# A change to a kernel

A Trainium2 kernel in raw Bass. Each change is traced through the code before it is run; then its result is given, and at the end why.

## The inputs

From the reference program:

~~~python
kernel_name = 'mk_flamingo_gated_d4_seqx_r8_16d327'
~~~

The reference program's inputs, by name, type and shape:

~~~text
x: float32 [4, 512, 128]
ctx_1024: float32 [4, 77, 128]
mask_SxS2_bk0: bool [512, 77]
mask_BxS2_ik0: int32 [4, 77]
mask_BxS2_if1: int32 [4, 77]
g_xattn: float32 [4]
g_ffn: float32 [4]
L0_xattn_Wq: float32 [128, 128]
L0_xattn_bq: float32 [128]
L0_xattn_Wk: float32 [128, 128]
L0_xattn_bk: float32 [128]
L0_xattn_Wv: float32 [128, 128]
L0_xattn_bv: float32 [128]
L0_xattn_Wo: float32 [128, 128]
L0_xattn_bo: float32 [128]
L0_ffn_Win: float32 [128, 64]
L0_ffn_bin_: float32 [64]
L0_ffn_W1: float32 [64, 16]
L0_ffn_b1: float32 [64, 16]
L0_ffn_W2: float32 [64, 16]
L0_ffn_b2: float32 [64]
L0_ffn_Wout: float32 [64, 128]
L0_ffn_bout: float32 [128]
L1_xattn_Wq: float32 [128, 128]
L1_xattn_bq: float32 [128]
L1_xattn_Wk: float32 [128, 128]
L1_xattn_bk: float32 [128]
L1_xattn_Wv: float32 [128, 128]
L1_xattn_bv: float32 [128]
L1_xattn_Wo: float32 [128, 128]
L1_xattn_bo: float32 [128]
L1_xattn_w1: float32 [64, 3]
L1_xattn_b1: float32 [64]
L1_xattn_w2: float32 [64, 64]
L1_xattn_b2: float32 [64]
L1_xattn_w3: float32 [1, 64]
L1_xattn_b3: float32 [1]
L1_ffn_router_w: float32 [128, 4]
L1_ffn_router_b: float32 [4]
L1_ffn_w1: float32 [4, 128, 512]
L1_ffn_w3: float32 [4, 128, 512]
L1_ffn_w2: float32 [4, 512, 128]
L2_xattn_Wq: float32 [128, 128]
L2_xattn_bq: float32 [128]
L2_xattn_Wk: float32 [128, 128]
L2_xattn_bk: float32 [128]
L2_xattn_Wv: float32 [128, 128]
L2_xattn_bv: float32 [128]
L2_xattn_Wo: float32 [128, 128]
L2_xattn_bo: float32 [128]
L2_ffn_gate_w: float32 [8, 128]
L2_ffn_rms_w: float32 [128]
L2_ffn_W1: float32 [8, 352, 128]
L2_ffn_W2: float32 [8, 352, 128]
L2_ffn_W3: float32 [8, 128, 352]
L3_xattn_W: float32 [128, 128]
L3_xattn_diagonal: float32 [128]
L3_ffn_W_experts: float32 [8, 128, 128]
L3_ffn_b_experts: float32 [8, 128]
L3_ffn_W_router: float32 [8, 128]
L3_ffn_b_router: float32 [8]
~~~

## The kernel

This version passes the check below. Parts that the changes do not touch are left out, as marked.

~~~python
import math
from contextlib import ExitStack
from itertools import chain
import concourse.bass as bass
from concourse import mybir
F32 = mybir.dt.float32
F32R = mybir.dt.float32r
BF16 = mybir.dt.bfloat16
ALU = mybir.AluOpType
ACT = mybir.ActivationFunctionType
AX = mybir.AxisListType
P = 128
T = 4
N = P * T
B = 4
STREAMS = 4
SIDES = 2
S2 = 77
S2E = S2 + S2 % 2
H = 16
HD = 8
G = 4
J = H // G
ROOT = float(HD) ** -0.5
OFF = float(2.0 ** 100)
PAD = -3.0e38
LOG_T_MIN, LOG_T_MAX = math.log(0.1), math.log(10.0)
LN_EPS = 1e-5
RMS_EPS = 1e-6
LAYERS = 4
ATTENTIONS = 3 * STREAMS
LAG = 2
# ... lines 33 to 37 left out
EMAX = 8
QK = 96
LG = 16
M0, I0 = 64, 16
C0 = M0 * I0 // P
def kind(u):
    half, i = u
    if half == "A" and i >= ATTENTIONS:
        return "F3" if (i - ATTENTIONS) % 2 else "A3"
    return half + str(i // STREAMS)
def stream(u):
    half, i = u
    return (i - ATTENTIONS) // 2 if half == "A" and i >= ATTENTIONS else i % STREAMS
def side(u):
    return SIDES if u[0] == "A" else u[1] % SIDES
def source(u):
    half, i = u
    if half == "F":
        return ("A", i)
    if i >= ATTENTIONS:
        return ("A", i - 1) if kind(u) == "F3" else ("F", ATTENTIONS - STREAMS + stream(u))
    return ("F", i - STREAMS) if i >= STREAMS else None
def merged(a, f):
    out, done = [], {"A": 0.0, "F": 0.0}
    todo = {"A": [w / sum(a) for w in a], "F": [w / sum(f) for w in f]}
    while todo["A"] or todo["F"]:
        half = "A" if not todo["F"] or (todo["A"] and done["A"] <= done["F"]) else "F"
        done[half] += todo[half].pop(0)
        out.append(half)
    return out
def pieces(width):
    return [(o, min(P, width - o)) for o in range(0, width, P)]
class Signal:
    def __init__(self, sem, seen, counts, name):
        self.sem, self.counts = sem, counts.setdefault(name, {})
        self.seen, self.total = seen.get(name, {}), 0
    def up(self, *key, by=1):
        self.total += by
        self.counts[key] = self.total
        return (self.sem, by)
    def at(self, *key):
        return (self.sem, self.seen[key] if self.seen else 1)
def build(nc, a, out, seen, counts):
    with ExitStack() as ctx:
        sems = []
        def sb(name, shape, dt=F32):
            return ctx.enter_context(nc.sbuf_tensor(name, shape, dt))
        def sig(name):
            s = ctx.enter_context(nc.semaphore(name))
            sems.append(s)
            return Signal(s, seen, counts, name)
        bank = [ctx.enter_context(nc.psum_tensor(f"bank{i}", [P, 512], F32)) for i in range(8)]
# ... lines 90 to 129 left out
        m3_w = [sb(f"m3_w_{part}", [P, MOE3 * P], F32R) for part in ("hi", "lo")]
        m3_b = sb("m3_b", [MOE3, P])
        mask_q = sb("mask_q", [P, T, S2], BF16)
        mask_k = sb("mask_k", [S2, N], BF16)
        KT = sb("KT", [QK + H, H, S2], F32R)
        VP = sb("VP", [S2, H, 32])
# ... lines 136 to 144 left out
        with ExitStack() as pro:
            def tmp(name, shape, dt=F32):
                return pro.enter_context(nc.sbuf_tensor(name, shape, dt))
# ... lines 148 to 165 left out
            NCH = MOE2 * F2 // P
# ... lines 167 to 190 left out
            def grouped(load, items):
                row, width = [], 0
                for src, dst in items:
                    k = src.shape[0]
                    if row and (width + k > 512):
                        groups.append((load, row))
                        row, width = [], 0
                    row.append((src, dst, width))
                    width += k
                groups.append((load, row))
            def split_parts(load, nat, w, count=NCH):
                grouped(load, [(nat[:, c, :], [part[:, c * P:(c + 1) * P] for part in w]) for c in range(count)])
                return list(range(len(groups) - -(-count // 4), len(groups)))
# ... lines 204 to 218 left out
            def kept(i):
                return (keptA if i % 2 and i not in split else keptD).at(i)
            block = pro.enter_context(nc.Block())
            @block.sync
            def _(sp):
# ... lines 224 to 258 left out
                sp.dma_start(m3_rb[:], a["L3_ffn_b_router"].rearrange("(o n) -> o n", o=1)).then_inc(*landed["small"].up(by=16))
                sp.dma_start(m3_b[:], a["L3_ffn_b_experts"]).then_inc(*landed["small"].up("all", by=16))
                xv = a["x"].rearrange("s (p t) d -> s p t d", t=T)
                for b in range(STREAMS):
# ... lines 263 to 339 left out
            def _(dve):
# ... lines 341 to 343 left out
                dve.wait_ge(*folded.at("mask8"))
                dve.tensor_scalar(mf[:], mf[:], -1.0, OFF, ALU.add, ALU.mult).then_inc(*folded.up("mask"))
                dve.wait_ge(*folded.at("mask"))
                dve.tensor_copy(mask_q[:], mf[:])
# ... lines 348 to 350 left out
                dve.wait_ge(*const.at("quad"))
                dve.tensor_reduce(hmask[:], quad[:].rearrange("p q j -> p j q"), AX.X, ALU.add)
                for i, (_, row) in enumerate(groups):
                    if i == first_turn:
# ... lines 355 to 358 left out
                    if i == first_turn:
# ... lines 360 to 365 left out
                        dve.wait_ge(*folded.at("binw"))
                        dve.tensor_tensor(nat_f0[:, 3, :], nat_f0[:, 3, :], nat_f0[:, 1, :], ALU.add).then_inc(*folded.up("b1"))
                    if i == m2_last:
                        dve.wait_ge(*kept(last_turn))
# ... lines 370 to 391 left out
                dve.wait_ge(*turned.at("columns"))
                dve.tensor_tensor(f0_bias[:], bank[0][:, 0:1], f0_bout[:], ALU.add)
                dve.tensor_tensor(bo_f[:].rearrange("o l n -> o (l n)"), bank[2][0:2, 0:3 * P], bo_f[:].rearrange("o l n -> o (l n)"), ALU.add) \
                    .then_inc(*folded.up("bo_whole"))
                dve.wait_ge(*folded.at("bo_whole"))
# ... lines 397 to 402 left out
                dve.scalar_tensor_tensor(out=bo[:], in0=bo_p[:, 1], scalar=ident[0:2, 1:2], in1=bo_p[:, 0],
                                         op0=ALU.mult, op1=ALU.add)
                dve.wait_ge(*landed["rows"].at("all"))
                dve.memset(x2p[:, :, S2:S2E].bitcast(F32), 0.0)
                for b in range(STREAMS):
# ... lines 408 to 413 left out
                    dve.tensor_scalar(mk[b][:, 1:2], mk[b][:, 0:1], 0.0, None, ALU.not_equal)
                    dve.tensor_scalar(mk[b][:, 3:4], mk[b][:, 3:4], -1.0, 1.0e4, ALU.add, ALU.mult)
                    dve.tensor_scalar(mr_f[:, 0, :], mr_f[:, 0, :], 0.0, None, ALU.not_equal).then_inc(*masks_ready.up("kept", b))
                    dve.wait_ge(*masks_ready.at("kept", b))
                    dve.tensor_scalar(mk[b][:, 2:3], mk[b][:, 1:2], -1.0, OFF, ALU.add, ALU.mult)
                    dve.tensor_scalar(mr[b][:, 0, 0:S2], mr_f[:, 0, :], -1.0, OFF, ALU.add, ALU.mult)
                    dve.memset(mr[b][:, :, S2:S2E], 0.0)
                    dve.tensor_scalar(mr[b][:, 1, 0:S2], mr_f[:, 1, :], -1.0, 1.0e4, ALU.add, ALU.mult) \
                        .then_inc(*masks_ready.up("all", b))
                for f, s in enumerate((ROOT / (N * S2), -ROOT / N, 1.0 / (N * (S2 - 1)))):
# ... lines 424 to 451 left out
def main(nc, a, out, v):
    ctx, sb, sig, bank = v["ctx"], v["sb"], v["sig"], v["bank"]
# ... lines 454 to 463 left out
    KT, VP, lg, pk = (v[n] for n in ("KT", "VP", "lg", "pk"))
    m1_w1, m1_w3, m1_w2, m2_w1, m2_w2, m2_w3, m2_rms, m3_w, m3_b = (v[n] for n in (
        "m1_w1", "m1_w3", "m1_w2", "m2_w1", "m2_w2", "m2_w3", "m2_rms", "m3_w", "m3_b"))
    def two(name, shape, dt=F32):
        return [sb(f"{name}{s}", shape, dt) for s in range(SIDES)]
    def three(name, shape, dt=F32):
        return [sb(f"{name}{s}", shape, dt) for s in range(SIDES + 1)]
    def each(name, shape, dt=F32):
        return [sb(f"{name}{b}", shape, dt) for b in range(STREAMS)]
# ... lines 473 to 486 left out
    xf_lo = [q[:, 1, :] for q in parts] + [Qs[:, 2, :]]
    gT = xfa[0:MOE3, :]
    nm = sb("nm", [P, T, H])
    ksum = sb("ksum", [P, G])
# ... lines 491 to 499 left out
    NPT = 5
    PTs = sb("PTs", [P, NPT, N])
    PT = [PTs[:, i, :] for i in range(NPT)]
# ... lines 503 to 513 left out
    Z = sb("Z", [P, 2, T, H])
# ... lines 515 to 519 left out
    (ctx_turned, ctx_ready, row_stats, mean_var, rstd_ready, x_normal,
     x_turned, xf_ready, xf_high, xf_low, x_done) = (sig(n) for n in (
        "ctx_turned ctx_ready row_stats mean_var rstd_ready x_normal "
        "x_turned xf_ready xf_high xf_low x_done").split())
    (k_psum, k_high, k_low, keys_ready, v_psum,
     values_ready, q_psum, q_high, q_low) = (sig(n) for n in (
# ... lines 526 to 535 left out
    (logits_psum, logits_vector, logits_less_max, gates_exp, gates_turned,
     gates_ready) = (sig(n) for n in (
        "logits_psum logits_vector logits_less_max gates_exp gates_turned "
        "gates_ready").split())
    rows_weighed, rows_paired, rows_summed = (sig(n) for n in "rows_weighed rows_paired rows_summed".split())
    (chunk_psum, chunk_act, chunk_silu, chunk_ready, ffn_psum,
     oT_ready, result_psum, stored) = (sig(n) for n in (
        "chunk_psum chunk_act chunk_silu chunk_ready ffn_psum "
        "oT_ready result_psum stored").split())
    ov = out.rearrange("s (p t) d -> s p t d", t=T)
    MHA = ("A0", "A1", "A2")
    NS = T * G
# ... lines 548 to 552 left out
    RING = (1, 0, 2, 3)
    TURN = (4, 5)
    EARLY = 6
    XA = {"A3": 2, "F3": 2}
    LATE = 1
    def ends_expert(k, n):
        return n + 1 == len(chunks[k]) or chunks[k][n + 1][0] > chunks[k][n][0]
    E3 = 4
    tiles = [(t, e) for t in range(T) for e in range(0, MOE3, E3)]
    def last_use(w):
        return result_psum.at(w) if kind(w) == "F0" else ffn_psum.at(w, "end")
    def by_dve(n):
        return n % 2 == 1
    def steps_pre(k):
        if k in MHA:
            return S1 + (13 if k == "A1" else 3)
        return {"F0": 5, "A3": 12}.get(k, 11)
    def steps_body(k):
        if k in MHA:
            return H + 1
        return {"A3": 3, "F0": 2 * (C0 + 1), "F3": len(tiles) + 1}.get(k) or 3 * (len(chunks[k]) + LATE)
    def steps_tail(k):
        return 7 if k in MHA else 2 if k == "F0" else 0
    def weights_a(u):
        k = kind(u)
        if k in MHA:
            block, after = (1.8, 0.8) if k == "A1" else (0.5, 0.6)
            pre = [1.0] * S0 + [block] * NS + [after] * (steps_pre(k) - S1)
            tail = [0.6] * steps_tail(k) if u[1] + 1 == ATTENTIONS else [0.5] * (steps_tail(k) + EARLY)
            return pre[EARLY if u[1] else 0:] + [0.75] * steps_body(k) + tail
        return [1.0] * (steps_pre(k) + steps_body(k))
    def steps_f(u):
        return steps_body(kind(u)) + steps_tail(kind(u))
    def weights_f(u):
        k = kind(u)
        if k == "F0":
            return [0.9, 0.9] * (C0 + 1) + [1.0] * steps_tail(k)
        return [0.7, 0.7, 1.1] * len(chunks[k]) + [0.1, 0.1, 1.1] * LATE
    beside = [[i + LAG] for i in range(ATTENTIONS - LAG)] + [[12, 13, 14, 15], [16, 17]]
    def turns():
        yield from "A" * len(weights_a(("A", 0)))
        yield from merged(weights_a(("A", 1)), [1.0] * steps_pre("F0"))
        for i in range(ATTENTIONS):
            yield from merged([w for j in beside[i] for w in weights_a(("A", j))], weights_f(("F", i)))
        for j in (18, 19):
            yield from "A" * len(weights_a(("A", j)))
    ORDER = list(turns())
# ... lines 600 to 616 left out
    UP = ups()
    def run(pre, body, tail):
        def attention():
            ahead = pre(("A", 0))
            for i in range(ATTENTIONS + 2 * STREAMS):
                yield from chain(ahead, body(("A", i)))
                ahead = pre(("A", i + 1))
                for at, _ in enumerate(tail(("A", i))):
                    yield
                    if i + 1 < ATTENTIONS and at < EARLY:
                        next(ahead)
                        yield
# ... lines 629 to 645 left out
    with nc.Block() as block:
        @block.sync
        def _(sp):
            for b in range(STREAMS):
                sp.wait_ge(*x_done.at(("A", ATTENTIONS + 2 * b + 1)))
                sp.dma_start(ov[b], x[b][:]).then_inc(*stored.up(b, by=16))
            sp.wait_ge(*stored.at(STREAMS - 1))
        @block.gpsimd
        def _(pool):
# ... lines 655 to 677 left out
            def body(u):
                for n in range(steps_body(kind(u))):
                    if kind(u) == "F3" and n % 2:
                        t = n // 2
                        y = weighed[t % 2]
                        pool.wait_ge(*rows_weighed.at(u, t))
                        pool.tensor_tensor(y[:, 0:2, :], y[:, 0:2, :], y[:, 2:4, :], ALU.add).then_inc(*rows_paired.up(u, t))
                        pool.wait_ge(*rows_paired.at(u, t))
                        pool.tensor_tensor(y[:, 0, :], y[:, 0, :], y[:, 1, :], ALU.add).then_inc(*rows_summed.up(u, t))
                    yield
            def tail(u):
                for _ in range(steps_tail(kind(u))):
                    yield
            run(pre, body, tail)
        @block.scalar
        def _(act):
            def copy_out(u, g):
                act.wait_ge(*out_psum.at(u, g))
                if g >= 2:
                    act.wait_ge(*out_turned.at(u, g - 2))
                elif g == 0 and u[1]:
                    act.wait_ge(*result_psum.at(("A", u[1] - 1)))
                act.activation(Os[:, g % 2, :], bank[2 + g % 2][:], ACT.Copy).then_inc(*out_kept.up(u, g))
            def pre(u):
                half, s, k, b = u[0], side(u), kind(u), stream(u)
                l = int(k[1])
                def normalized():
                    act.wait_ge(*x_turned.at(u, T - 1))
                    act.activation((xfa if half == "A" else xff[s])[:], bank[XA.get(k, 1) if half == "A" else UP[u, "x"]][:], ACT.Copy, scale=m2_rms[:, 0:1] if k == "F2" else 1.0) \
                        .then_inc(*xf_ready.up(u))
                for i in range(steps_pre(k)):
                    if k in MHA:
# ... lines 710 to 712 left out
                        if i == 3:
# ... lines 714 to 720 left out
                            for g in range(G):
                                act.activation(Ksp[:, g, :].bitcast(F32R), bank[0][0:QK, g * S2:(g + 1) * S2], ACT.Identity,
                                               bias=bcol[0:QK, l, 1, g:g + 1],
                                               accum_out=ksum[0:QK, g:g + 1] if l == 1 else None).then_inc(*k_high.up(u, g))
                        if i == 4:
                            normalized()
                        if Q0 < i <= Q0 + G:
                            g = i - Q0 - 1
                            act.wait_ge(*q_psum.at(u, g))
                            act.activation(Qs[0:QK, g, :], bank[RING[g % 4]][0:QK, :], ACT.Identity, bias=bcol[0:QK, l, 0, g:g + 1],
                                           accum_out=qsum[0:QK, g:g + 1] if l == 1 else None).then_inc(*q_high.up(u, g))
                        if l == 1 and S0 + 2 <= i < S1 + 2:
# ... lines 733 to 739 left out
                            for j in range(0 if by_dve(n) else J):
                                op = act.activation(Eb[:, n % 4, j * S2:(j + 1) * S2],
                                                    bank[RING[(G + n) % 4]][:, j * S2:(j + 1) * S2], ACT.Exp, scale=ROOT,
                                                    bias=nms[:, t, g * J + j:g * J + j + 1],
                                                    accum_out=Z[:, 0, t, g * J + j:g * J + j + 1])
                            op.then_inc(*block_exp.up(u, n))
# ... lines 746 to 749 left out
                        if i == S1 + 6:
                            act.wait_ge(*temp_psum.at(u, 0))
                            act.activation(hid[:, 0, :], bank[0][0:64, 0:H], ACT.Gelu, bias=t_b1[:, 0:1]).then_inc(*temp_scalar.up(u, 0))
                        if i == S1 + 8:
                            act.wait_ge(*temp_psum.at(u, 1))
                            act.activation(hid[:, 1, :], bank[1][0:64, 0:H], ACT.Gelu, bias=t_b2[:, 0:1]).then_inc(*temp_scalar.up(u, 1))
                        if i == S1 + 11:
                            act.wait_ge(*temp_vector.at(u, "clip"))
# ... lines 758 to 770 left out
                    elif k in router:
                        E = router[k][2]
# ... lines 773 to 778 left out
                        if i == 10 and k == "F3":
                            act.wait_ge(*xf_low.at(u))
                            act.wait_ge(*gates_turned.at(u))
                            act.activation(gT, bank[2][0:E, :], ACT.Copy).then_inc(*gates_ready.up(u))
                    yield
            def body(u):
                half, s, k, b = u[0], side(u), kind(u), stream(u)
                l = int(k[1])
                if k in MHA:
                    for h in range(H):
# ... lines 789 to 793 left out
                        act.activation(PT[h % NPT][0:S2, :], bank[h % 2][0:S2, :], ACT.Exp,
                                       scale=invt[:, 2, h:h + 1] if l == 1 else ROOT,
                                       bias=mk[b][:, 2:3] if l == 2 else 0.0).then_inc(*probs_ready.up(u, h))
                        if h % J == 0 and h:
                            copy_out(u, h // J - 1)
# ... lines 799 to 801 left out
                if k == "A3":
                    act.wait_ge(*scores_psum.at(u, 0))
                    act.activation(PT[0][0:S2, :], bank[0][0:S2, :], ACT.Exp, bias=mk[b][:, 3:4]).then_inc(*probs_ready.up(u, 0))
                    yield
                    yield
                    yield
                    return
                def room_in(n):
                    if n >= 3:
                        act.wait_ge(*ffn_psum.at(u, n - 3))
                    elif n == 0 and u[1]:
                        act.wait_ge(*last_use(("F", u[1] - 1)))
                if k == "F0":
                    for c in range(C0):
# ... lines 816 to 818 left out
                        act.activation(hb[c % 3], bank[TURN[c % 2]][:], ACT.Relu, scale=f0_cols[:, 0, c:c + 1],
                                       bias=f0_cols[:, 1, c:c + 1]).then_inc(*chunk_act.up(u, c))
                        yield
                    yield
# ... lines 823 to 833 left out
                if k == "F3":
                    act.wait_ge(*logits_vector.at(u, "whole"))
                    if b:
                        act.wait_ge(*x_done.at(("A", u[1] - 2)))
                    for n, (t, e) in enumerate(tiles):
                        if e:
                            if t >= 2:
                                act.wait_ge(*x_done.at(u, t - 2, "rest"))
                            act.wait_ge(*chunk_psum.at(u, n))
                            for j in range(E3):
                                op = act.activation(weighed[t % 2][:, j, :], bank[n % 2][:, j * P:(j + 1) * P], ACT.Copy,
                                                    scale=gw[s][:, t, e + j:e + j + 1])
# ... lines 846 to 848 left out
            def tail(u):
                k = kind(u)
                for i in range(steps_tail(k)):
# ... lines 852 to 856 left out
                    if k == "F0" and i == 0:
                        act.wait_ge(*ffn_psum.at(u, "end"))
                        act.activation(oT, bank[7][:], ACT.Identity, bias=f0_bias[:, 0:1]) \
                            .then_inc(*oT_ready.up(u))
                    yield
            run(pre, body, tail)
        @block.vector
        def _(dve):
            def divide(u, g):
                dve.wait_ge(*out_turned.at(u, g))
                if g == 0 and u[1]:
                    dve.wait_ge(*att_turned.at(("A", u[1] - 1)))
                turned = bank[2 + g % 2][:].rearrange("p (t j c) -> p t j c", t=T, j=J)
                dve.reciprocal(rden[:, g], turned[:, :, :, HD]).then_inc(*out_divided.up(u, g, "inv"))
                dve.wait_ge(*out_divided.at(u, g, "inv"))
                dve.tensor_tensor(att[:, :, 32 * g:32 * g + 32].rearrange("p t (j d) -> p t j d", d=HD),
                                  turned[:, :, :, 0:HD], rden[:, g].unsqueeze(3).to_broadcast([P, T, J, HD]),
                                  ALU.mult).then_inc(*out_divided.up(u, g))
            def pre(u):
                half, s, k, b = u[0], side(u), kind(u), stream(u)
                l = int(k[1])
                def statistics():
                    if source(u) is None:
                        dve.wait_ge(*in_x[b].at("all"))
                    else:
                        dve.wait_ge(*x_done.at(source(u)))
                    for t in range(T):
                        dve.bn_stats(stats[half][s][:, t, :], x[b][:, t, :]).then_inc(*row_stats.up(u, t))
                    for t in range(T):
                        dve.wait_ge(*row_stats.at(u, t))
                        op = dve.bn_aggr(mv[half][s][:, t, :], stats[half][s][:, t, :])
                    op.then_inc(*mean_var.up(u))
                def normalize():
# ... lines 890 to 896 left out
                    if k == "F2":
                        for t in range(T):
                            dve.wait_ge(*x_normal.at(u, t))
                            dve.scalar_tensor_tensor(out=x[b][:, t, :], in0=xn[:, t, :], scalar=gates_col[:, 1, 2:3],
                                                     in1=x[b][:, t, :], op0=ALU.mult, op1=ALU.add).then_inc(*x_normal.up(u, t, "x"))
                        dve.wait_ge(*rstd_ready.at(u, "rms"))
                        for t in range(T):
# ... lines 904 to 926 left out
                def weigh_experts(E):
                    dve.wait_ge(*gates_exp.at(u))
                    dve.wait_ge(*logits_vector.at(u, "sel"))
                    if k == "F3":
                        dve.tensor_reduce(gs[s][:, 0, :], gw[s][:, :, 0:E], AX.X, ALU.add).then_inc(*logits_vector.up(u, "sum"))
                        dve.wait_ge(*logits_vector.at(u, "sum"))
                    dve.tensor_tensor(gw[s][:, :, 0:E], gw[s][:, :, 0:E], chosen[half][:, :, 0:E], ALU.mult) \
                        .then_inc(*logits_vector.up(u, "kept"))
                    dve.wait_ge(*logits_vector.at(u, "kept"))
                    if k != "F3":
                        dve.tensor_reduce(gs[s][:, 0, :], gw[s][:, :, 0:E], AX.X, ALU.add).then_inc(*logits_vector.up(u, "sum"))
                        dve.wait_ge(*logits_vector.at(u, "sum"))
                    dve.reciprocal(gs[s][:, 1, :], gs[s][:, 0, :]).then_inc(*logits_vector.up(u, "inv"))
# ... lines 940 to 946 left out
                for i in range(steps_pre(k)):
# ... lines 948 to 951 left out
                    if k in MHA:
                        if i == 4:
                            dve.wait_ge(*k_high.at(u, G - 1))
                            for g in range(G):
                                dve.scalar_tensor_tensor(out=Ksp[32:64, g, :], in0=bank[0][32:64, g * S2:(g + 1) * S2],
                                                         scalar=bcol[32:64, l, 1, g:g + 1], in1=Ksp[32:64, g, :],
                                                         op0=ALU.add, op1=ALU.subtract).then_inc(*k_low.up(u, g))
                        if i == 5:
                            dve.wait_ge(*v_psum.at(u))
# ... lines 961 to 969 left out
                        if Q0 + 2 <= i < Q0 + 2 + G:
                            g = i - Q0 - 2
                            dve.wait_ge(*q_high.at(u, g))
                            dve.scalar_tensor_tensor(out=Qs[64:QK, g, :], in0=bank[RING[g % 4]][64:QK, :],
                                                     scalar=bcol[64:QK, l, 0, g:g + 1], in1=Qs[64:QK, g, :].bitcast(F32),
                                                     op0=ALU.add, op1=ALU.subtract).then_inc(*q_low.up(u, g))
                        if S0 < i <= S1:
                            n = i - S0 - 1
# ... lines 978 to 982 left out
                        if l == 1 and S0 + 4 <= i < S1 + 4:
                            n = i - S0 - 4
                            t, g = n // G, n % G
                            if by_dve(n):
                                dve.wait_ge(*block_exp.at(u, n))
                                dve.tensor_reduce(Z[:, 0, t, J * g:J * g + J], Eb[:, n % 4, :].rearrange("p (h k) -> p h k", k=S2),
                                                  AX.X, ALU.add)
                            dve.wait_ge(*block_squared.at(u, n))
                            dve.tensor_reduce(Z[:, 1, t, J * g:J * g + J], Eq[:, n % 4, :].rearrange("p (h k) -> p h k", k=S2),
                                              AX.X, ALU.add).then_inc(*temp_vector.up(u, "sums", n))
                        if l == 1 and S0 < i <= S1:
                            n = i - S0 - 1
# ... lines 995 to 999 left out
                            else:
                                if n >= 4:
                                    dve.wait_ge(*temp_vector.at(u, "sums", n - 4))
                                dve.tensor_tensor(Eb[:, n % 4, :].rearrange("p (h k) -> p h k", k=S2),
                                                  bank[RING[(G + n) % 4]][:, 0:J * S2].rearrange("p (h k) -> p h k", k=S2),
                                                  nm[:, t, J * g:J * g + J].unsqueeze(2).to_broadcast([P, J, S2]), ALU.add) \
                                    .then_inc(*block_less_max.up(u, n))
                        if i == S1 + 4:
                            dve.wait_ge(*temp_vector.at(u, "sums", NS - 1))
                            dve.reciprocal(nms[:], Z[:, 0]).then_inc(*temp_vector.up(u, "inv"))
                            dve.tensor_reduce(feat[:, 1, :], nm[:].rearrange("p t h -> p h t"), AX.X, ALU.add)
                            dve.tensor_tensor(pk[0:QK], qsum[0:QK], ksum[0:QK], ALU.mult).then_inc(*temp_vector.up(u, "pk"))
                            dve.wait_ge(*temp_vector.at(u, "inv"))
# ... lines 1013 to 1020 left out
                            dve.wait_ge(*temp_vector.at(u, "z3"))
                            dve.tensor_reduce(feat[:, 2, :], zt[:].rearrange("p t h -> p h t"), AX.X, ALU.add) \
                                .then_inc(*temp_vector.up(u, "feat"))
                        if i == S1 + 10:
                            dve.wait_ge(*temp_psum.at(u, 2))
                            dve.tensor_scalar(invt[:, 0, :], bank[0][0:S2, 0:H], t_b3[:, 0:1], LOG_T_MIN, ALU.add, ALU.max) \
                                .then_inc(*temp_vector.up(u, "low"))
                            dve.wait_ge(*temp_vector.at(u, "low"))
# ... lines 1029 to 1041 left out
                            dve.tensor_tensor(x2p[:, 1, 0:S2], x2r[:], x2p[:, 0, 0:S2].bitcast(F32), ALU.subtract) \
                                .then_inc(*q_low.up(u, 1))
                        if i == 7:
                            dve.wait_ge(*q_high.at(u, 0))
                            dve.scalar_tensor_tensor(out=x1r[1], in0=bank[0][:], scalar=0.0, in1=x1r[0].bitcast(F32),
                                                     op0=ALU.max, op1=ALU.subtract).then_inc(*x1_parts.up(u, "low"))
                        if i == 9:
                            dve.wait_ge(*block_psum.at(u, 0))
                            dve.tensor_reduce(nm3[:], bank[1][:, 0:T * S2E].rearrange("p (t k) -> p t k", k=S2E)[:, :, 0:S2], AX.X, ALU.max,
                                              negate=True).then_inc(*maxima.up(u, 0))
                    elif k in router:
                        E = router[k][2]
                        if i == 6:
                            two_largest(E)
                            if True:
                                dve.wait_ge(*xf_high.at(u))
                                dve.tensor_tensor(xf_lo[s], xff[s][:], xf_hi[s].bitcast(F32), ALU.subtract).then_inc(*xf_low.up(u))
                        if i == 8:
                            weigh_experts(E)
                    yield
            def body(u):
                half, s, k, b = u[0], side(u), kind(u), stream(u)
                l = int(k[1])
                gate = gates_col[:, 0 if k[0] == "A" else 1, l:l + 1]
                if k in MHA:
                    for h in range(H):
                        if h % J == 3 and h > J:
                            divide(u, h // J - 1)
                        yield
                    yield
                    return
                if k == "A3":
                    yield
                    dve.wait_ge(*out_psum.at(u, 0))
                    for c in (2, 3):
                        op = dve.reciprocal(gs3[:, 0, 2 * (c - 2):2 * (c - 2) + 2],
                                            bank[c][:].rearrange("p (t c) -> p t c", t=2)[:, :, P])
                    op.then_inc(*x3_inverse.up(u, "inv"))
                    dve.wait_ge(*x3_inverse.at(u, "inv"))
                    dve.tensor_scalar(gs3[:, 1, :], gs3[:, 0, :], gate, None, ALU.mult).then_inc(*x3_inverse.up(u, "gate"))
                    yield
                    dve.wait_ge(*x3_inverse.at(u, "gate"))
                    for t in range(T):
                        op = dve.scalar_tensor_tensor(out=x[b][:, t, :], in0=bank[2 + t // 2][:, t % 2 * 256:t % 2 * 256 + P],
                                                      scalar=gs3[:, 1, t:t + 1], in1=x[b][:, t, :],
                                                      op0=ALU.mult, op1=ALU.add)
                    op.then_inc(*x_done.up(u))
                    yield
                    return
                if k == "F0":
                    for _ in range(steps_body(k)):
                        yield
                def gated(e):
                    dve.wait_ge(*ffn_psum.at(u, "expert", e))
                    for t in range(T):
                        op = dve.scalar_tensor_tensor(out=x[b][:, t, :], in0=bank[7][:, t * P:(t + 1) * P], scalar=gw[s][:, t, e:e + 1],
                                                      in1=x[b][:, t, :], op0=ALU.mult, op1=ALU.add)
                    op.then_inc(*x_done.up(*((u,) if e + 1 == router[k][2] else (u, e))))
                if k in chunks:
                    todo = chunks[k]
                    def gate(n):
                        m = todo[n][3]
                        h = hb[n % 3][0:m, :]
                        dve.wait_ge(*chunk_silu.at(u, n))
                        dve.wait_ge(*chunk_psum.at(u, n))
                        dve.tensor_tensor(h, h, bank[TURN[1]][0:m, :], ALU.mult).then_inc(*chunk_ready.up(u, n))
                    for n in range(len(todo) + LATE):
                        yield
                        yield
                        if n < len(todo):
                            e, i, o, m = todo[n]
                            h = hb[n % 3][0:m, :]
                            dve.wait_ge(*chunk_act.at(u, n))
                            dve.scalar_tensor_tensor(out=h, in0=h, scalar=1.0, in1=bank[UP[u, n]][0:m, :], op0=ALU.add, op1=ALU.mult) \
                                .then_inc(*chunk_silu.up(u, n))
                            gate(n)
                        if n >= LATE and ends_expert(k, n - LATE):
                            gated(todo[n - LATE][0])
                        yield
                if k == "F3":
                    dve.wait_ge(*ffn_psum.at(u, "bias"))
                    dve.tensor_tensor(x[b][:].rearrange("p t d -> p (t d)"), bank[3][:],
                                      x[b][:].rearrange("p t d -> p (t d)"), ALU.add).then_inc(*x_done.up(u, "bias"))
                    dve.wait_ge(*x_done.at(u, "bias"))
                    def rest(t):
                        dve.wait_ge(*rows_summed.at(u, t))
                        dve.wait_ge(*x_done.at(u, t, E3 - 1))
                        dve.tensor_tensor(x[b][:, t, :], weighed[t % 2][:, 0, :], x[b][:, t, :], ALU.add) \
                            .then_inc(*x_done.up(*((u,) if t + 1 == T else (u, t, "rest"))))
                    for n, (t, e) in enumerate(tiles):
                        if e == 0:
                            dve.wait_ge(*chunk_psum.at(u, n))
                            for j in range(E3):
                                if j:
                                    dve.wait_ge(*x_done.at(u, t, j - 1))
                                dve.scalar_tensor_tensor(out=x[b][:, t, :], in0=bank[n % 2][:, j * P:(j + 1) * P],
                                                         scalar=gw[s][:, t, j:j + 1], in1=x[b][:, t, :],
                                                         op0=ALU.mult, op1=ALU.add).then_inc(*x_done.up(u, t, j))
                            if t:
                                rest(t - 1)
                        yield
                    rest(T - 1)
                    yield
            def tail(u):
                half, s, k, b = u[0], side(u), kind(u), stream(u)
                for i in range(steps_tail(k)):
                    if k in MHA and i == 2:
                        divide(u, G - 1)
                    if i == steps_tail(k) - 1:
                        l = int(k[1])
                        dve.wait_ge(*result_psum.at(u))
                        dve.scalar_tensor_tensor(out=x[b][:].rearrange("p t d -> p (t d)"), in0=bank[3 if half == "A" else 4][:],
                                                 scalar=gates_col[:, 0 if k[0] == "A" else 1, l:l + 1],
                                                 in1=x[b][:].rearrange("p t d -> p (t d)"), op0=ALU.mult, op1=ALU.add) \
                            .then_inc(*x_done.up(u))
                    yield
            run(pre, body, tail)
        @block.tensor
        def _(pe):
            reader = {}
            def free(b):
                if b in reader:
                    signal, *key = reader[b]
                    pe.wait_ge(*signal.at(*key))
            def busy(times):
                for _ in range(times):
                    pe.matmul(bank[7][:, 0:T * S2], identb[:], mask_q[:].rearrange("p t k -> p (t k)"), start=True, stop=True)
            def turn(u, g):
                free(2 + g % 2)
                pe.wait_ge(*out_kept.at(u, g))
                for t in range(T):
                    op = pe.transpose(bank[2 + g % 2][:, t * P:(t + 1) * P], Os[:, g % 2, t * P:(t + 1) * P], ident[:])
                op.then_inc(*out_turned.up(u, g))
                reader[2 + g % 2] = (out_divided, u, g)
            def pre(u):
                half, s, k, y = u[0], side(u), kind(u), stream(u)
                l = int(k[1])
                c, xn, xf = (XA.get(k, 1), xna, xfa) if half == "A" else (UP[u, "x"], xnf, xff[s])
                def transpose_x():
                    free(c)
                    for t in range(T):
                        pe.wait_ge(*(x_normal.at(u, t, "y") if k == "F2" else x_normal.at(u, t)))
                        pe.transpose(bank[c][:, t * P:(t + 1) * P], xn[:, t, :], ident[:]).then_inc(*x_turned.up(u, t))
                    reader[c] = (xf_ready, u)
                alone = half == "A" and y == STREAMS - 1 and k in ("A3", "F3")
                for i in range(steps_pre(k)):
                    if alone and i > 3:
                        if k == "A3" and i == 4:
                            free(7)
                        busy(4)
                    if k in MHA:
                        if i == 0 and k == "A0":
                            pe.wait_ge(*in_ctx[y].at("all"))
                            free(1)
                            pe.transpose(bank[1][:, 0:S2], ctxn[y][:, 0:P], ident[0:S2, 0:S2]).then_inc(*ctx_turned.up(y))
                            reader[1] = (ctx_ready, y)
                        if i == 2:
                            free(0)
                            pe.wait_ge(*ctx_ready.at(y))
                            pe.matmul(bank[0][0:S2, G * S2:G * S2 + P], ctxT[y][:], Wv[l][:], start=True, stop=True) \
                                .then_inc(*v_psum.up(u))
                            for g in range(G):
                                op = pe.matmul(bank[0][0:QK, g * S2:(g + 1) * S2], WkR[l][:, g, :], ctxT[y][:], start=True, stop=True)
                            op.then_inc(*k_psum.up(u))
                            reader[0] = (k_low, u, G - 1)
                        if i == 3:
                            transpose_x()
                        if Q0 <= i < S0:
                            g = i - Q0
                            b = RING[g % 4]
                            pe.wait_ge(*xf_ready.at(u))
# ... lines 1213 to 1294 left out
                    elif k in router:
# ... lines 1296 to 1308 left out
                        if i == 9 and k == "F3":
# ... lines 1310 to 1313 left out
                            op.then_inc(*gates_turned.up(u))
                            reader[c] = (gates_ready, u)
                    yield
            def body(u):
# ... lines 1318 to 1320 left out
                    def weigh(g):
                        free(2 + g % 2)
                        for j in range(J):
                            h = g * J + j
                            pe.wait_ge(*probs_ready.at(u, h))
                            op = pe.matmul(bank[2 + g % 2][32 * j:32 * j + 32, :], VP[:, h, :], PT[h % NPT][0:S2, :],
                                           start=True, stop=True, tile_position=(0, 32 * j))
                        op.then_inc(*out_psum.up(u, g))
                        reader[2 + g % 2] = (out_kept, u, g)
                    def scores(h):
                        if u[1] < LAG:
                            busy(2)
                        b = h % 2
                        free(b)
                        dst = bank[b][0:S2, :]
                        if l == 0:
                            pe.matmul(dst, identb[0:S2, 0:S2], mask_k[:], start=True, stop=False)
                        pe.wait_ge(*maxima_ready.at(u, h // J))
                        pe.matmul(dst, KT[:, h, :], Qs[0:QK + H, h // J, :], start=l != 0, stop=True).then_inc(*scores_psum.up(u, h))
                        reader[b] = (probs_ready, u, h)
# ... lines 1341 to 1352 left out
                if k == "A3":
# ... lines 1354 to 1361 left out
                    free(3)
                    pe.wait_ge(*probs_ready.at(u, 0))
                    for t in range(T):
                        op = pe.matmul(bank[2 + t // 2][:, t % 2 * 256:t % 2 * 256 + P + 1], PT[0][0:S2, t * P:(t + 1) * P],
                                       ctxn[y][:], start=True, stop=True)
                    op.then_inc(*out_psum.up(u, 0))
                    reader[2] = reader[3] = (x_done, u)
                    yield
                    yield
                    return
                xf = xff[s]
                if k == "F0":
                    def down(c):
                        if c == 0:
                            free(7)
                        pe.wait_ge(*chunk_act.at(u, c))
                        pe.matmul(bank[7][:], f0_out[:, c, :], hb[c % 3], start=c == 0, stop=c == C0 - 1) \
                            .then_inc(*ffn_psum.up(u, c))
                    pe.wait_ge(*xf_ready.at(u))
                    for c in range(C0):
                        d = TURN[c % 2]
                        free(d)
                        pe.matmul(bank[d][:], f0_in[:, c * P:(c + 1) * P], xf[:], start=True, stop=True) \
                            .then_inc(*chunk_psum.up(u, c))
                        reader[d] = (chunk_act, u, c)
                        yield
                        if c >= 1:
                            down(c - 1)
                        yield
                    yield
                    down(C0 - 1)
                    ffn_psum.counts[(u, "end")] = ffn_psum.counts[(u, C0 - 1)]
                    reader[7] = (oT_ready, u)
                    yield
                if k in chunks:
                    todo = chunks[k]
                    def exact(dst, w_hi, w_lo, x_hi, x_lo):
                        pe.matmul(dst, w_lo, x_hi, start=True, stop=False)
                        pe.matmul(dst, w_hi, x_hi, start=False, stop=False)
                        return pe.matmul(dst, w_hi, x_lo, start=False, stop=True)
                    def down(n):
                        e, i, o, m = todo[n]
                        if i == 0:
                            free(7)
                        pe.wait_ge(*chunk_ready.at(u, n))
                        wd = m1_w2[0:m, e, i, :] if k == "F1" else m2_w3[0:m, e, i, :]
                        for t in range(T):
                            op = pe.matmul(bank[7][:, t * P:(t + 1) * P], hb[n % 3][0:m, t * P:(t + 1) * P], wd,
                                           start=i == 0 and t == 0, stop=ends_expert(k, n) and t == T - 1)
                        op.then_inc(*ffn_psum.up(u, n))
                        if ends_expert(k, n):
                            ffn_psum.counts[(u, "expert", e)] = ffn_psum.counts[(u, n)]
                            reader[7] = (x_done, u) if e + 1 == router[k][2] else (x_done, u, e)
                    for n, (e, i, o, m) in enumerate(todo):
                        if k == "F1":
                            (wu, wul), (wg, wgl) = ([w[:, e, o:o + m] for w in pair] for pair in (m1_w1, m1_w3))
                        else:
                            (wu, wul), (wg, wgl) = ([w[:, e * F2 + o:e * F2 + o + m] for w in pair] for pair in (m2_w1, m2_w2))
                        bu, bg = UP[u, n], TURN[1]
                        free(bu)
                        if n == 0:
                            pe.wait_ge(*xf_low.at(u))
                        exact(bank[bu][0:m, :], wu, wul, xf_hi[s], xf_lo[s]).then_inc(*chunk_psum.up(u, n, "up"))
                        reader[bu] = (chunk_silu, u, n)
                        yield
                        free(bg)
                        exact(bank[bg][0:m, :], wg, wgl, xf_hi[s], xf_lo[s]).then_inc(*chunk_psum.up(u, n))
                        reader[bg] = (chunk_ready, u, n)
                        yield
                        if n >= LATE:
                            down(n - LATE)
                        yield
                    for n in range(len(todo) - LATE, len(todo)):
                        yield
                        yield
                        down(n)
                        if n + 1 == len(todo):
                            ffn_psum.counts[(u, "end")] = ffn_psum.counts[(u, n)]
                        yield
                if k == "F3":
                    pe.wait_ge(*gates_ready.at(u))
                    free(3)
                    for t in range(T):
                        op = pe.matmul(bank[3][:, t * P:(t + 1) * P], gT[:, t * P:(t + 1) * P], m3_b[:], start=t == 0, stop=t == T - 1)
                    op.then_inc(*ffn_psum.up(u, "bias"))
                    reader[3] = (x_done, u, "bias")
                    pe.wait_ge(*xf_low.at(u))
                    for n, (t, e) in enumerate(tiles):
                        d = n % 2
                        free(d)
                        for xp, wp in ((xf_lo, 0), (xf_hi, 1), (xf_hi, 0)):
                            op = pe.matmul(bank[d][:], xp[s][:, t * P:(t + 1) * P], m3_w[wp][:, e * P:(e + E3) * P],
                                           start=xp is xf_lo, stop=xp is xf_hi and wp == 0)
                        op.then_inc(*chunk_psum.up(u, n))
                        reader[d] = (rows_weighed, u, t) if e else (x_done, u, t, E3 - 1)
                        yield
                    yield
            def tail(u):
                k = kind(u)
                l = int(k[1])
                for i in range(steps_tail(k)):
                    if k == "F0" and i == 1:
                        free(4)
                        pe.wait_ge(*oT_ready.at(u))
                        for t in range(T):
                            op = pe.transpose(bank[4][:, t * P:(t + 1) * P], oT[:, t * P:(t + 1) * P], ident[:])
                        op.then_inc(*result_psum.up(u))
                        reader[4] = (x_done, u)
                    if k in MHA and i == 1:
                        turn(u, G - 1)
                    if k in MHA and i == 3:
                        free(2)
                        pe.wait_ge(*out_divided.at(u, G - 1))
                        for t in range(T):
                            op = pe.transpose(bank[2][:, t * P:(t + 1) * P], att[:, t, :], ident[:])
                        op.then_inc(*att_turned.up(u))
                        reader[2] = (attT_ready, u)
                    if k in MHA and i == 5:
                        free(3)
                        pe.wait_ge(*attT_ready.at(u))
                        pe.matmul(bank[3][:], ones_r[:], bo[:, l:l + 1, :].to_broadcast([2, T, P]), start=True, stop=False)
                        for t in range(T):
                            op = pe.matmul(bank[3][:, t * P:(t + 1) * P], attT[:, t * P:(t + 1) * P], Wo[l][:],
                                           start=False, stop=t == T - 1)
                        op.then_inc(*result_psum.up(u))
                        reader[3] = (x_done, u)
                    yield
            run(pre, body, tail)
_INS = """x ctx_1024 mask_SxS2_bk0 mask_BxS2_ik0 mask_BxS2_if1 g_xattn g_ffn
L0_xattn_Wq L0_xattn_bq L0_xattn_Wk L0_xattn_bk L0_xattn_Wv L0_xattn_bv L0_xattn_Wo L0_xattn_bo
L0_ffn_Win L0_ffn_bin_ L0_ffn_W1 L0_ffn_b1 L0_ffn_W2 L0_ffn_b2 L0_ffn_Wout L0_ffn_bout
L1_xattn_Wq L1_xattn_bq L1_xattn_Wk L1_xattn_bk L1_xattn_Wv L1_xattn_bv L1_xattn_Wo L1_xattn_bo
L1_xattn_w1 L1_xattn_b1 L1_xattn_w2 L1_xattn_b2 L1_xattn_w3 L1_xattn_b3
L1_ffn_router_w L1_ffn_router_b L1_ffn_w1 L1_ffn_w3 L1_ffn_w2
L2_xattn_Wq L2_xattn_bq L2_xattn_Wk L2_xattn_bk L2_xattn_Wv L2_xattn_bv L2_xattn_Wo L2_xattn_bo
L2_ffn_gate_w L2_ffn_rms_w L2_ffn_W1 L2_ffn_W2 L2_ffn_W3
L3_xattn_W L3_xattn_diagonal L3_ffn_W_experts L3_ffn_b_experts L3_ffn_W_router L3_ffn_b_router""".split()
def kernel(**inputs):
    import numpy as _np
    import concourse.bacc as _bacc
    from concourse import mybir as _mybir
    from concourse.bass_utils import run_bass_kernel_spmd as _run
    def program(seen, counts):
        nc = _bacc.Bacc("TRN2", target_bir_lowering=False, num_devices=1)
        arrays, args = {}, {}
        for name in _INS:
            arr = _np.ascontiguousarray(inputs[name])
            arrays[f"in_{name}_dram"] = arr
            args[name] = nc.dram_tensor(f"in_{name}_dram", arr.shape, _mybir.dt.from_np(arr.dtype),
                                        kind="ExternalInput").ap()
        out = nc.dram_tensor("out_0_dram", (B, N, P), _mybir.dt.float32, kind="ExternalOutput").ap()
        build(nc, args, out, seen, counts)
        return nc, arrays
    counts = {}
    program({}, counts)
    nc, arrays = program(counts, {})
    r = _run(nc, [arrays], core_ids=[0])
    return r.results[0]["out_0_dram"]
~~~

## The check

Each version is built for the chip and then run in the instruction-level simulator with its race detector on. The run must end, and the outputs must be finite and agree with the reference within bounds. A version can fail by a data race, a semaphore race, a deadlock, NaN or inf, wrong values, a read of memory that it has not written, or a refusal by the build. The simulator fills memory that was never written with NaN and refuses most reads of bytes that still belong to an earlier tile. The race detector takes semaphore waits and drains, with what follows from them, as order. Queue order serves between TensorE's matmuls and transposes, except in the row-tile case below; on another engine it does not order a compute instruction's write after an earlier compute instruction's read, whatever the distance. It also counts as data races, when nothing orders them, two engines on one PSUM bank and 32-partition quadrant, reads included; two matmuls from different row tiles of one tiling mode into one bank and quadrant; and two Pool instructions in which different Q7 cores both read or both write the same 16 partitions, the cores being counted from each operand's start partition. A wait on an engine's compute instruction covers its earlier compute instructions. Most reads of SBUF or PSUM bytes last written under another tensor's name are refused, padding included.

## Change 1, to the kernel above

~~~diff
--- before.py
+++ after.py
@@ -1119,16 +1119,18 @@
                             gated(todo[n - LATE][0])
                         yield
                 if k == "F3":
-                    dve.wait_ge(*ffn_psum.at(u, "bias"))
-                    dve.tensor_tensor(x[b][:].rearrange("p t d -> p (t d)"), bank[3][:],
-                                      x[b][:].rearrange("p t d -> p (t d)"), ALU.add).then_inc(*x_done.up(u, "bias"))
-                    dve.wait_ge(*x_done.at(u, "bias"))
                     def rest(t):
                         dve.wait_ge(*rows_summed.at(u, t))
                         dve.wait_ge(*x_done.at(u, t, E3 - 1))
                         dve.tensor_tensor(x[b][:, t, :], weighed[t % 2][:, 0, :], x[b][:, t, :], ALU.add) \
                             .then_inc(*x_done.up(*((u,) if t + 1 == T else (u, t, "rest"))))
                     for n, (t, e) in enumerate(tiles):
+                        if n == 2:
+                            dve.wait_ge(*x_done.at(u, 0, E3 - 1))
+                            dve.wait_ge(*ffn_psum.at(u, "bias"))
+                            dve.tensor_tensor(x[b][:].rearrange("p t d -> p (t d)"), bank[3][:],
+                                              x[b][:].rearrange("p t d -> p (t d)"), ALU.add).then_inc(*x_done.up(u, "bias"))
+                            dve.wait_ge(*x_done.at(u, "bias"))
                         if e == 0:
                             dve.wait_ge(*chunk_psum.at(u, n))
                             for j in range(E3):
@@ -1439,14 +1441,15 @@
                             ffn_psum.counts[(u, "end")] = ffn_psum.counts[(u, n)]
                         yield
                 if k == "F3":
-                    pe.wait_ge(*gates_ready.at(u))
-                    free(3)
-                    for t in range(T):
-                        op = pe.matmul(bank[3][:, t * P:(t + 1) * P], gT[:, t * P:(t + 1) * P], m3_b[:], start=t == 0, stop=t == T - 1)
-                    op.then_inc(*ffn_psum.up(u, "bias"))
-                    reader[3] = (x_done, u, "bias")
                     pe.wait_ge(*xf_low.at(u))
                     for n, (t, e) in enumerate(tiles):
+                        if n == 2:
+                            pe.wait_ge(*gates_ready.at(u))
+                            free(3)
+                            for t in range(T):
+                                op = pe.matmul(bank[3][:, t * P:(t + 1) * P], gT[:, t * P:(t + 1) * P], m3_b[:], start=t == 0, stop=t == T - 1)
+                            op.then_inc(*ffn_psum.up(u, "bias"))
+                            reader[3] = (x_done, u, "bias")
                         d = n % 2
                         free(d)
                         for xp, wp in ((xf_lo, 0), (xf_hi, 1), (xf_hi, 0)):
~~~

### Trace

1. Hunks in order.
- Hunk 1 (vector, `body`, F3): the add of `bank[3]` into `x[b]` moves from before the tile loop to its n == 2 trip. A new `dve.wait_ge(*x_done.at(u, 0, E3 - 1))` stands in front. It touches `x[b]`, bank 3, `ffn_psum` "bias" and `x_done` "bias".
- Hunk 2 (tensor, `body`, F3): the wait on `gates_ready`, `free(3)`, the four bias matmuls into bank 3 and `reader[3]` move to n == 2. `xf_low` is now the first wait. It touches banks 3, 0 and 1, `gT` and `m3_b`.

2. Loop shape. `tiles` pairs t in 0..3 with e in steps of 4. `weighed` holds one group of four rows per t and `if e` handles everything beyond the first group, which fits MOE3 = 8 (`EMAX = 8`; the constant's own line is left out). So n = 0..7 is (0,0),(0,4),(1,0),(1,4),(2,0),(2,4),(3,0),(3,4). The n == 2 trip is (1,0), and it is reached exactly once on both engines. `steps_body` is `len(tiles) + 1` = 9, with eight yields in the loop and one after it, unchanged.

3. Vector, n = 0. It waits for `chunk_psum.at(u, 0)`, then four ops accumulate into `x[b][:, 0, :]`, each after the first waiting for `x_done.at(u, t, j - 1)`. The old bias wait stood before these. Three things might have leaned on it: the writes of `gw[s]`, the earlier readers of `x[b]`, and earlier writes to `x[b]`.

4. `gw[s]`, read as scalar `gw[s][:, t, j:j + 1]`: does a wait still order its last write? The old chain was weigh_experts, the PE gate transposes, `gates_ready`, then the bias matmul. The tensor transposes that increment `gates_turned` sit in `pre` at i == 9, so they stand before every body matmul on the tensor queue. Their wait on the gates is in left-out lines 1310-1313, but a transpose of the gates must follow their writing. A wait held in the tensor queue holds the n = 0 matmul behind it too, and matmuls complete in program order by the Trainium skill's TensorE page. The increment of `chunk_psum` n = 0 therefore comes after that wait, and the vector wait on `chunk_psum` carries the same order. `gates_ready` itself only adds ScalarE's copy into `gT`, which n = 0 does not read.

5. `x[b]`: earlier writes and readers. Its last write is A3's, on the vector engine, and `statistics` waits for `x_done.at(source(u))`. Whatever engine normalizes, the tensor engine waits for `x_normal.at(u, t)` for all four t in `transpose_x`, ahead of `chunk_psum` n = 0. Reads of the old `x[b]` are thus finished before the first accumulation. This closes without the bias wait.

6. Vector, n = 1: e = 4, no vector work. At n = 2 it waits for `x_done` (u,0,3), which covers all four accumulations into row group 0, since each one waited for the one before. It then waits for `ffn_psum` "bias", adds all of `x[b]`, increments and waits for its own increment. The four ops of t = 1 read `x[b][:, 1, :]` after that wait. `rest(0)` waits for (u,0,3), a smaller count than the bias one, so is the bias write to row group 0 ordered before it? The vector engine has already waited for "bias" earlier in its stream, so yes.

7. Later trips: n = 4 does t = 2 and `rest(1)`; n = 6 does t = 3 and `rest(2)`; after the loop `rest(3)` increments `(u,)`. Bias is added once to all four row groups, after t = 0's first four experts and before the others. Addition order changes rounding only.

8. Counts. `x_done` is incremented by the vector engine alone, and in the printed lines `ffn_psum` by the tensor engine alone. `Signal.up` records totals in the first build and `at` reads them in the second, so moving "bias" past (u,0,0..3) gives those keys lower totals and "bias" a higher one. Every key waited on is still raised: (u,"bias"), (u,0,3), (u,t,"rest").

9. Tensor, n = 0 and 1. The wait on `xf_low` comes first, and it follows the vector subtraction that waited for `xf_high`, so `xf_hi` and `xf_lo` are both complete. `free(0)` and `free(1)` are as before. Did `free(3)` give n = 0 an order it now lacks? At that point bank 3's printed last reader is A3's `x_done`, which already precedes this unit's statistics and so its `x_normal`. Nothing is lost.

10. Tensor, n = 2. `gates_ready` comes from ScalarE's copy in `pre` at i == 10, before ScalarE's body work, so it does not depend on any F3 tile. Bias goes to bank 3 with start at t = 0 and stop at t = 3; the PSUM page has `first_mm` clear only bits of that bank, and no other group is open there. Tiles go to banks 0 and 1. Then `free(0)` waits for `reader[0]` = (x_done, u, 0, 3), raised in vector step 0.

11. Can the waits form a cycle? Vector n = 2 needs bias; bias needs `gates_ready` and the old bank 3 reader, and stands before the tensor's n = 2 tile. That tile needs only (u,0,3). Tensor n = 3 needs `rows_weighed` (u,0), which ScalarE raises after n = 1's matmul. ScalarE's t = 2 tile waits for (u,0,"rest"), which needs `rows_summed` (0) from Pool and the vector step of n = 2. Every edge goes backward or stays inside step 2 from tensor to vector, so interleaving with the F half adds no loop: both engines emit the pair in the same turn.

12. `gT = xfa[0:MOE3, :]` is now read later. Who overwrites it? The next attention unit's `normalized()` on ScalarE, which waits for `x_turned` of that unit. Those transposes are issued after F3's body on the tensor queue (F3 has zero tail steps), so the bias matmuls are done. Bank 3's next attention use in A3 meets `free(3)` on (x_done, u, "bias"). The bank choice in `ups` is left out; it is untouched and goes through `reader`.

13. Operands: the matmuls and the add are the same instructions, only moved. No new memory or dtype appears.

14. Weighing: no fault was found. The riskiest new access is the n = 0 scalar read of `gw[s]` without the bias wait, closed by `dve.wait_ge(*chunk_psum.at(u, n))` behind the tensor's earlier `gates_turned` transposes. The next is `rest(0)` against the bias add, closed by `dve.wait_ge(*x_done.at(u, "bias"))`. The forecast is that the version will pass, with a little doubt for the left-out lines.

Verdict before the run: it passes the check (chance of passing: 93 in 100).

### Result

The version deadlocked.

~~~text
DeadlockException: Deadlock detected!
simulate(): machine quiescent with 31 timeline(s) still parked — deadlock:
  core 0 I-11531: parked on SemWait { wait: SyncWait { sync_type: semaphore, id: 138, ant_name: Some("x_done"), wait_mode: sem_ge_imm, wait_value: Some(71), wait_reg: None }, receive_overhead_ns: 29 }
  core 0 I-2909: parked on SemWait { wait: SyncWait { sync_type: semaphore, id: 178, ant_name: Some("chunk_psum"), wait_mode: sem_ge_imm, wait_value: Some(284), wait_reg: None }, receive_overhead_ns: 8 }
[cut]
~~~

## Trying a fix

The visible waits are `x_done` for at least 71 and `chunk_psum` for 284; the message is cut and names no engine, but the first is likely the tensor engine's. In its F3 body the moved `for t in range(T)` sits inside `for n, (t, e) in enumerate(tiles)`, so it leaves `t` at 3 on the n == 2 trip, where the tile's `t` is 1. That tile multiplies row group 3, and `reader[0]` becomes (x_done, u, 3, 3). At n = 4 `free(0)` waits for that count, which the vector engine raises only after tile 6. The tensor engine must issue tile 4 first, so the waits close a cycle. The repair must keep the tile's `t` through the bias block. Renaming the bias index does so at its source. The vector block has no such loop.

~~~diff
--- before.py
+++ after.py
@@ -1447,6 +1447,6 @@
                             pe.wait_ge(*gates_ready.at(u))
                             free(3)
-                            for t in range(T):
-                                op = pe.matmul(bank[3][:, t * P:(t + 1) * P], gT[:, t * P:(t + 1) * P], m3_b[:], start=t == 0, stop=t == T - 1)
+                            for r in range(T):
+                                op = pe.matmul(bank[3][:, r * P:(r + 1) * P], gT[:, r * P:(r + 1) * P], m3_b[:], start=r == 0, stop=r == T - 1)
                             op.then_inc(*ffn_psum.up(u, "bias"))
                             reader[3] = (x_done, u, "bias")
~~~

With index `r`, tile 2 reads row group 1 and `reader[0]` names (x_done, u, 1, 3), which the vector engine raises before tile 4 is needed. The same rename cures the wrong operand slice. No semaphore count or tensor changes. The remaining doubt is bank 3: the left-out `ups` might lend it to the other half during the tile loop, so that the later `free(3)` waits for vector work behind the bias wait. A pass is still the likelier outcome. Chance of passing: 86 in 100.

The patched version passed the check.

The run confirms that the rename ends the deadlock and that the values agree; the patched version was not run on a chip. The patch cures the fault and gives up nothing: the bias block stays at n == 2, with no wait added. The forecast's doubt that `ups` might lend bank 3 was a guess at left-out lines, and the passing run shows no such fault. The printed code shows no other place to mend.

## Why change 1 failed

The rule comes from the code: Python's loop variable outlives its loop, so an inner loop that reuses an outer name changes every later use in that trip. In the passing kernel the bias loop stood before the tile loop, whose tuple then set `t` afresh. A chip would hang too (not run): the Trainium skill's page on debugging hangs lists an unsatisfiable set of semaphore waits as a cause.

The trace in hindsight. Step 10 stopped short. It followed the bias matmuls "with start at t = 0 and stop at t = 3" and then took `reader[0]` from the n = 0 trip, without running what the n == 2 trip stores after the inner loop.

Step 11 inherits the error: "Every edge goes backward or stays inside step 2" fails at n = 4, a trip of the tensor engine that was never run by hand. The later trips of step 7 are not reached, since the vector engine stops at its n = 4 wait, and step 14's "no fault was found" falls with step 11.

Step 13, "the same instructions, only moved", holds for the bias matmuls and the add but misses the n = 2 tile matmul, whose slice of `xf_hi` and `xf_lo` changed with them. That would give wrong values had the run gone on (not run). Step 8's list of keys waited on lacks (u, 3, 3), and it checked that each key is raised, not when. The patched version passes with the rename alone, so the moved waits needed no other change.

To carry over. When a block with its own loop is moved into another loop, compare the loop variable names and rerun every line after the block in that trip with the value the inner loop leaves behind, including keys stored for a later wait.
